# Relative-position attention, then six layers of windowed attention and gated feed-forward

A Trainium2 kernel in Tile, and a series of changes to it. Each change is traced through the code, then its result is given.

`rel_attention` normalises eight batches of 512 tokens, stores them turned in `xt`, and adds the attention result to the residual that `give` writes to `out`. `local_layers` is a generator that `rel_attention` starts and `kernel_body` drains; it runs six layers of windowed rotary attention and gated feed-forward on `xt`. `xt` has channels on partitions: channels 0 to 63 hold token s in column s, channels 64 to 127 hold it in column s + 1, with column 0 zeroed. In the last layer `finish` turns `xt` back through PSUM, adds it to `res`, which was loaded from `out`, and stores the sum. Rotating tile pools hold the buffers, and the framework derives semaphores from each tile's access history, while the TensorE order of the attention part is fixed by `tc.manual_schedule`.

## The inputs

The reference program's inputs, by name, type and shape:

~~~text
L0_attn_x: float32 [8, 512, 128]
L0_attn_W_q: float32 [128, 128]
L0_attn_b_q: float32 [128]
L0_attn_W_k: float32 [128, 128]
L0_attn_b_k: float32 [128]
L0_attn_W_v: float32 [128, 128]
L0_attn_b_v: float32 [128]
L0_attn_W_o: float32 [128, 128]
L0_attn_b_o: float32 [128]
L0_attn_rel_k_table: float32 [5, 8]
L0_attn_rel_v_table: float32 [5, 8]
L0_ffn_Wqkv: float32 [6, 128, 3072]
L0_ffn_q_scale: float32 [6, 64]
L0_ffn_k_scale: float32 [6, 64]
L0_ffn_Wo: float32 [6, 1024, 128]
L0_ffn_ln_g: float32 [6, 128]
L0_ffn_ln_b: float32 [6, 128]
L0_ffn_W1: float32 [6, 128, 682]
L0_ffn_b1: float32 [6, 682]
L0_ffn_W2: float32 [6, 341, 128]
L0_ffn_b2: float32 [6, 128]
~~~

## The kernel

This version passes the check below. Parts that the changes do not touch are left out, as marked.

~~~python
import math
from contextlib import ExitStack
import numpy as np
import concourse.bass as bass
import concourse.tile as tile
from concourse import mybir
from concourse._compat import with_exitstack
from concourse.masks import make_identity
F32 = mybir.dt.float32
F32R = mybir.dt.float32r
BF16 = mybir.dt.bfloat16
I32 = mybir.dt.int32
AF = mybir.ActivationFunctionType
ALU = mybir.AluOpType
AX = mybir.AxisListType
PSUM = bass.MemoryType.PSUM
P = 128
B, S, E = 8, 512, 128
NT = S // P
NEG = -1.0e30
AH, AD = 16, 8
VW = AH * (AD + 1) + 32 - (AD + 1)
INV = 1.0 / math.sqrt(AD)
PSA = (2, 3, 2)
GROUPS = (((0, 1, 2, 3),), ((0, 1), (2, 3)), ((0,), (1,), (2,), (3,)), ((0,), (1,), (2,), (3,)))
RING = 5
LAG = 4
READY = 13
ENG = dict(ou="A", qs="P", ks="P", mask="P", p6=9)
EARLY = ((6 * 44, 8, 9), (8 * 44 + 9, 2, 9))
DEPTH = 6
H, D = 16, 64
INNER = H * D
W = 32
ORDERS = (
    "p0 p1 v0 f s0 w2 + p2 f p3 q0 f f q1 s1 w2 k0 v1 w1 a0 r a1 w1 k1 v2 v3",
    "p0 s0 w2 p1 p2 v0 q0 f p3 f + f q1 s1 w2 k0 v1 w1 a0 r a1 w1 k1 v2 v3 f",
    "p0 p1 s0 w2 v0 v1 f p2 q0 q1 p3 s1 w2 k0 w1 + a0 r a1 w1 k1 v2 v3",
    "p0 p1 s0 w2 v0 f p2 q0 + q1 p3 v1 s1 w2 k0 w1 a0 r a1 w1 k1 v2 v3",
)
AHEAD = {17 - t: ("table", (t,)) for t in range(NT)}
AHEAD |= {28 - 3 * c: ("projection", (c,)) for c in range(4)}
PSB = (2, 6)
VAR = {'Z': '', 'N': '', 'C': '0', 'D': 0, 'hl': 'P', 'xl': 'P', 'fl': 'P', 'v': 'AAAA', 'q': 'AA', 'k': 'AA', 'pr': 'P', 'R5': 0, 'lo2': 'V'}
NW = P // W
QK_SCALE = 8.0
DFF = int(E * 4 * 2 / 3)
FCH = [(c, min(P, DFF - c)) for c in range(0, DFF, P)]
LN_EPS = 1e-5
LATE = ((slice(0, E // 2), 0), (slice(E // 2, E), 1))
RSQRT = float(0x5F3759DF)
def rsqrt(nc, y, x, t, s=None):
    v = nc.vector
    v.tensor_scalar(y.bitcast(I32), x.bitcast(I32), -0.5, RSQRT, ALU.mult, ALU.add)
    v.tensor_mul(t, x, y)
    v.tensor_mul(t, t, y)
    if s is None:
        v.scalar_tensor_tensor(t, t, -10 / 3, t, ALU.add, ALU.mult)
    else:
        v.tensor_scalar_add(s, t, -10 / 3)
        v.tensor_mul(t, t, s)
    v.scalar_tensor_tensor(y, t, 5.0, y, ALU.add, ALU.mult)
    v.tensor_mul(t, x, y)
    v.scalar_tensor_tensor(t, t, -0.5 * (3 / 8) ** 3, y, ALU.mult, ALU.mult)
    v.scalar_tensor_tensor(y, t, 1.5 * (3 / 8), y, ALU.add, ALU.mult)
@with_exitstack
def kernel_body(ctx: ExitStack, tc: tile.TileContext, i: dict, out: bass.AP):
    nc = tc.nc
    const = ctx.enter_context(tc.tile_pool(name="const", bufs=1))
    state = ctx.enter_context(tc.tile_pool(name="state", bufs=1))
    ident = const.tile([P, P], F32, name="ident")
    make_identity(nc, ident)
    ident_b = const.tile([P, P], BF16, name="ident_b")
    nc.vector.tensor_copy(ident_b, ident)
    xt = state.tile([P, B, S + 1], F32, name="xt")
    nc.vector.memset(xt[:, :, 0:1], 0.0)
    spare = {}
    layers = local_layers(tc, i, ident, ident_b, xt, out, spare)
    rel_attention(tc, i, ident, ident_b, xt, out, layers, spare)
    for _ in layers:
        pass
@with_exitstack
def rel_attention(ctx: ExitStack, tc, i, ident, ident_b, xt, out, layers, spare):
    nc = tc.nc
    next(layers)
    cp = ctx.enter_context(tc.tile_pool(name="a_const", bufs=1))
    p2 = ctx.enter_context(tc.tile_pool(name="a_p2", bufs=2))
    p6 = ctx.enter_context(tc.tile_pool(name="a_p6", bufs=ENG["p6"]))
    p9 = ctx.enter_context(tc.tile_pool(name="a_p9", bufs=9))
    ps_e = ctx.enter_context(tc.tile_pool(name="a_e", bufs=PSA[1], space=PSUM))
    ps_t = ctx.enter_context(tc.tile_pool(name="a_t", bufs=PSA[2], space=PSUM))
    ps_o = ctx.enter_context(tc.tile_pool(name="a_o", bufs=1, space=PSUM))
    spare["pool"] = ps_t
    before = ExitStack()
    bp = before.enter_context(tc.tile_pool(name="a_before", bufs=2, side="right"))
    ps_s = before.enter_context(tc.tile_pool(name="a_s", bufs=PSA[0], space=PSUM, side="right"))
    work = {}
    def rows(x, b):
        return x[b].rearrange("(t p) e -> p t e", p=P)
    def fetch(b):
        x = bp.tile([P, NT, E], F32, name="a_x", bufs=1)
        nc.sync.dma_start(out=x, in_=rows(i["x"], b))
        work[b] = {"x": x, "own": [], "v": [], "kv": [], "q": [], "p": {}}
    def fetch_again(b):
        x = work[b]["x"] = p2.tile([P, NT, E], F32, name="a_res", bufs=1)
        nc.sync.dma_start(out=x, in_=rows(i["x"], b))
        nc.gpsimd.tensor_add(x, x, bias["o"].unsqueeze(1).to_broadcast([P, NT, E]))
    fetch(0)
    weights = cp.tile([P, 4 * E], F32, name="a_weights")
    nc.scalar.dma_start(out=weights, in_=i["a_weights"])
    wqkv, wo = weights[:, : 3 * E], weights[:, 3 * E :]
    given = p2.tile([P, 4 * E + 6 * AD], F32, name="a_biases", tag="a_held", bufs=1)
    nc.sync.dma_start(out=given, in_=i["a_biases"].partition_broadcast(P))
    bias = {n: given[:, k * E : (k + 1) * E] for k, n in enumerate("qkvo")}
    for k, n in enumerate(("k0", "k1", "k2", "v0", "v1", "v2")):
        bias[n] = bp.tile([P, E], F32, name=f"a_bias_{n}", bufs=1)
        nc.gpsimd.tensor_add(
            bias[n].rearrange("p (h d) -> p h d", d=AD),
            bias[n[0]].rearrange("p (h d) -> p h d", d=AD),
            given[:, 4 * E + k * AD : 4 * E + (k + 1) * AD]
            .unsqueeze(1)
            .to_broadcast([P, AH, AD]),
        )
    masks = p2.tile([P, 2 * (P + 1) + 1], F32, name="a_masks", tag="a_res", bufs=1)
    nc.scalar.dma_start(out=masks, in_=i["a_masks"])
    mask_b = bp.tile([P, P + 1], BF16, name="a_mask_b", bufs=1)
    nc.gpsimd.tensor_copy(mask_b, masks[:, : P + 1])
    mask = bp.tile([P, S], F32, name="a_mask", bufs=1)
    nc.gpsimd.memset(mask, 0.0)
    nc.gpsimd.tensor_copy(mask[:, S - P - 1 :], masks[:, : P + 1])
    first = cp.tile([P, 1], F32, name="a_first")
    nc.gpsimd.tensor_copy(first, masks[:, 2 * (P + 1) :])
    kept = [n % RING for n in range(B * NT - 2, B * NT)]
    qz = [
        (cp if n in kept else bp).tile([P, 4, 4, P], F32R, name=f"a_qz{n}", bufs=1)
        for n in range(RING)
    ]
    kTs = [
        (cp if n == (B - 1) % 2 else bp).tile([P, 4, S], F32R, name=f"a_kT{n}", bufs=1)
# ... lines 140 to 142 left out
    for n in range(2):
        t = bp.tile([P, AH, 32], F32, name=f"a_qs{n}", bufs=1)
        nc.gpsimd.memset(t[:, :, 3 * AD :], 0.0)
        qs.append(t)
    for n in range(2):
        t = bp.tile([P, AH, 32], F32, name=f"a_ks{n}", bufs=1)
        nc.gpsimd.memset(t[:, :, 3 * AD :], 0.0)
        nc.gpsimd.memset(t[:, :, 3 * AD : 3 * AD + 2], 1.0)
        ks.append(t)
    vs = [cp.tile([P, NT, VW], F32, name=f"a_v{n}") for n in range(2)]
    for n in "qo":
        kept = cp.tile([P, E], F32, name=f"a_bias_{n}")
        nc.gpsimd.tensor_copy(kept, bias[n])
        bias[n] = kept
    xT = bp.tile([P, S + 1], F32, name="a_xT", bufs=1)
    nc.gpsimd.memset(xT[:, 0:1], 0.0)
    zero = bp.tile([P, 1], F32, name="a_zero", bufs=1)
    nc.gpsimd.memset(zero, 0.0)
    def clear(n):
        for g in range(4):
            rows_of_g = qz[n][:, g].rearrange("p j q -> p (j q)")
            if n == 1:
                nc.scalar.copy(rows_of_g, zero.to_broadcast([P, S]))
                continue
            engine = nc.vector if n == 0 and g % 2 else nc.gpsimd
            engine.memset(rows_of_g.bitcast(F32), 0.0)
    def clear_values():
        for v in vs:
            nc.gpsimd.memset(v, 0.0)
            nc.gpsimd.memset(v[:, :, AD : AH * (AD + 1) : AD + 1], 1.0)
    def of_head(v, t):
        return v[:, t, : AH * (AD + 1)].rearrange("p (h d) -> p h d", d=AD + 1)[:, :, 0:AD]
    def heads(t):
        return t.rearrange("p (h d) -> p h d", d=AD)
    def wide(t):
        return t.unsqueeze(2).to_broadcast([P, AH, AD])
    def twice(t):
        return heads(t).unsqueeze(2).to_broadcast([P, AH, 2, AD])
    def turn(src):
        tr = ps_t.tile([P, 4, P], F32, name="a_turn_ps", tag="t")
        for g in range(4):
            nc.tensor.transpose(
                tr[:, g, :], src[:, 4 * g : 4 * g + 4, :].rearrange("p h r -> p (h r)"), ident
            )
        return tr
    def norm(b):
        x = work[b]["x"]
        bn = bp.tile([P, NT, 6], F32, name="a_bn")
        mv = bp.tile([P, NT, 2], F32, name="a_mv")
        for t in range(NT):
            nc.vector.bn_stats(bn[:, t, :], x[:, t, :])
            nc.vector.bn_aggr(mv[:, t, :], bn[:, t, :])
        var = bp.tile([P, NT], F32, name="a_var")
        nc.vector.tensor_scalar_add(var, mv[:, :, 1], LN_EPS)
        rstd = bp.tile([P, NT], F32, name="a_rstd")
        rsqrt(nc, rstd, var, bp.tile([P, NT], F32, name="a_rt"))
        for t in range(NT):
            nc.vector.tensor_scalar(
                x[:, t, :], x[:, t, :], mv[:, t, 0:1], rstd[:, t : t + 1], ALU.subtract, ALU.mult
            )
    def turn_x(b):
        tr = ps_t.tile([P, NT, P], F32, name="a_xn_ps", tag="t")
        for t in range(NT):
            nc.tensor.transpose(tr[:, t, :], work[b]["x"][:, t, :], ident)
        nc.scalar.copy(xT[:, 1 : S + 1], tr.rearrange("p t q -> p (t q)"))
        for r, c in LATE:
            nc.scalar.copy(xt[r, b, c : c + S], tr[r])
    def project(b, t):
        w = work[b]
        ps = ps_t.tile([P, 3, E], F32, name="a_tok_ps", tag="t")
        nc.tensor.matmul(
            ps.rearrange("p a e -> p (a e)"),
            lhsT=xT[:, 1 + t * P : 1 + (t + 1) * P],
            rhs=wqkv,
            start=True,
            stop=True,
        )
        ps1 = ps_t.tile([P, 2, E], F32, name="a_tok1_ps", tag="t")
        nc.tensor.matmul(
            ps1.rearrange("p a e -> p (a e)"),
            lhsT=xT[:, t * P : (t + 1) * P],
            rhs=wqkv[:, E:],
            start=True,
            stop=True,
        )
        q = bp.tile([P, E], F32, name="a_q")
        nc.vector.tensor_add(q, ps[:, 0, :], bias["q"])
        k0 = bp.tile([P, E], F32, name="a_k0", bufs=1)
        nc.vector.tensor_add(k0, ps[:, 1, :], bias["k0"])
        kv = bp.tile([P, 2, E], F32, name="a_kv", bufs=4)
        nc.scalar.copy(kv, ps[:, 1:3, :])
        kv1 = bp.tile([P, 2, E], F32, name="a_kv1", bufs=4)
# ... lines 235 to 244 left out
    def own(b, t):
        w = work[b]
        q, (kv, kv1) = w["q"][t], w["kv"][t]
        k1 = bp.tile([P, E], F32, name="a_k1", tag="a_k1", bufs=1)
        k2 = bp.tile([P, E], F32, name="a_k2", bufs=1)
        nc.gpsimd.tensor_add(k1, kv1[:, 0, :], bias["k1"])
        nc.gpsimd.tensor_add(k2, kv[:, 0, :], bias["k2"])
        s = p9.tile([P, 3, AH], F32, name="a_s", bufs=12)
# ... lines 253 to 259 left out
    def rows_of(b, t):
        return qz[(NT * b + t) % RING]
    def turn_q(b, t):
        q = bp.tile([P, 4, P], F32, name="a_qT", bufs=1)
        nc.scalar.copy(q.bitcast(F32R), turn(qs[t % 2]))
        for j in range(4):
            r = slice(32 * j, 32 * j + 32)
            nc.sync.dma_start(
                out=rows_of(b, t)[r, :, j, :].bitcast(F32), in_=q[r]
            )
    def turn_k(b, t):
        w = work[b]
        if t == 0:
            w["kT"] = kTs[b % 2]
        nc.scalar.copy(w["kT"][:, :, t * P : (t + 1) * P], turn(ks[t % 2]))
    def maxima(b, t, g):
# ... lines 276 to 281 left out
        for j in range(0, 4, m):
            sc = ps_s.tile([P, S], F32, name="a_sc_ps")
            sc = sc[:, : m * n].rearrange("p (a k) -> p a k", a=m)
            if m > 1:
                nc.tensor.matmul(
                    sc[:, :, first_key:],
                    lhsT=ident_b,
                    rhs=mask_b[:, P + 1 - width :].unsqueeze(1).to_broadcast([P, m, width]),
                    start=True,
                    stop=False,
                    skip_group_check=True,
                )
            for a in range(m):
                nc.tensor.matmul(
                    sc[:, a, :],
                    lhsT=rows_of(b, t)[:, g, j + a, :],
                    rhs=w["kT"][:, g, :n],
                    start=m == 1,
                    stop=a == m - 1,
                    skip_group_check=True,
                )
            h = 4 * g + j
            if m > 1:
                nc.vector.reduce_max(s[:, 0, h : h + m], sc, axis=AX.X)
            else:
                nc.vector.tensor_tensor_reduce(
                    out=sc[:, 0, :],
                    in0=sc[:, 0, :],
                    in1=mask[:, S - n :],
                    scale=1.0,
# ... lines 312 to 315 left out
                )
            yield
    def take_off(b, t):
        w = work[b]
        s = w["own"][t]
        nm = bp.tile([P, AH], F32, name="a_nm")
        nc.vector.tensor_reduce(
            nm, s.rearrange("p a h -> p h a"), AX.X, ALU.max, negate=True
        )
        parts = w["parts"] = bp.tile([P, 4, 2, 4], F32, name="a_parts")
# ... lines 326 to 329 left out
        s = s[:, 1:3, :]
        nc.gpsimd.tensor_add(s, s, nm.unsqueeze(1).to_broadcast([P, 2, AH]))
        nc.scalar.activation(s, s, AF.Exp, scale=INV)
    def turn_maxima(b, t):
        tr = ps_t.tile([32, P], F32, name="a_nm_ps", tag="t")
        nc.tensor.transpose(tr, work[b]["parts"].rearrange("p j r g -> p (j r g)"), ident)
        nmT = bp.tile([32, P], F32, name="a_nmT")
        nc.scalar.copy(nmT.bitcast(F32R), tr)
        for j in range(4):
            r = 32 * j + 3 * AD
            nc.sync.dma_start(
                out=rows_of(b, t)[r : r + 2, :, j, :].bitcast(F32),
                in_=nmT[8 * j : 8 * j + 8, :],
            )
    def value(b, t):
        w = work[b]
        kv, kv1 = w["kv"][t]
        nc.gpsimd.tensor_add(of_head(vs[b % 2], t), heads(kv[:, 1, :]), heads(bias["v0"]))
        v = p9.tile([P, E], F32, name="a_vo")
        v1 = bp.tile([P, E], F32, name="a_v1", tag="a_k1", bufs=1)
        s = w["own"][t]
        nc.gpsimd.tensor_add(v, kv1[:, 1, :], bias["v1"])
        nc.gpsimd.tensor_add(v1, kv[:, 1, :], bias["v2"])
        nc.gpsimd.tensor_mul(heads(v), heads(v), wide(s[:, 1, :]))
# ... lines 354 to 357 left out
    def exponentials(b, t, g, c):
        w = work[b]
        ps = ps_e.tile([P, 4, P], F32, name="a_st_ps")
# ... lines 361 to 367 left out
        pr = w["p"][t, g, c] = p6.tile([P, 4, P], F32, name="a_p")
# ... lines 369 to 380 left out
    def product(b, t, groups):
        w = work[b]
        if groups[0] == 0:
            w["o"] = ps_o.tile([P, 4, P], F32, name="a_o_ps")
# ... lines 385 to 398 left out
        if groups[-1] == 3:
            w["sum"] = p2.tile([P, 4, P], F32, name="a_ou")
            nc.scalar.copy(w["sum"], o)
    def join(b, t):
        w = work[b]
        s, v = w["own"][t], w["v"][t]
        tr = ps_t.tile([P, 4, P], F32, name="a_ou_ps", tag="t")
        for g in range(4):
            nc.tensor.transpose(tr[:, g, :], w["sum"][:, g, :], ident)
        got = tr.rearrange("p g (h d) -> p (g h) d", d=32)
        rs = p2.tile([P, AH], F32, name="a_rs")
        nc.vector.tensor_add(rs, got[:, :, AD], s[:, 0, :])
        nc.vector.reciprocal(rs, rs)
        nc.vector.tensor_add(heads(v), got[:, :, 0:AD], heads(v))
        nc.gpsimd.tensor_mul(heads(v), heads(v), wide(rs))
    def turn_joined(b):
        w = work[b]
        tr = ps_t.tile([P, NT, P], F32, name="a_oT_ps", tag="t")
        for t in range(NT):
            nc.tensor.transpose(tr[:, t, :], w["v"][t], ident)
        w["oT"] = p2.tile([P, NT, P], F32, name="a_oT", tag="a_held", bufs=1)
        nc.scalar.copy(w["oT"], tr)
    def give(b):
        w = work.pop(b)
        y = ps_t.tile([P, NT, E], F32, name="a_y_ps", tag="t")
        for t in range(NT):
            nc.tensor.matmul(y[:, t, :], lhsT=w["oT"][:, t, :], rhs=wo, start=True, stop=True)
        x = w["x"]
        nc.vector.tensor_add(x, x, y)
        nc.sync.dma_start(out=rows(out, b), in_=x)
# ... lines 429 to 431 left out
    def at(u, step, *args):
        due.setdefault(u, []).append((step, args))
# ... lines 434 to 469 left out
    def maxima_of(b):
        for t in range(NT):
            for g in range(4):
                yield from maxima(b, t, g)
    maxs = iter(())
    with tc.manual_schedule(engines={nc.tensor.engine}):
        for u in range(min(due), max(due) + 1):
# ... lines 477 to 486 left out
            for step, args in todo:
                if step is not product:
                    step(*args)
def local_layers(tc, i, ident, ident_b, xt, out, spare):
    with ExitStack() as ctx:
        yield from steps_of_layers(ctx, tc, i, ident, ident_b, xt, out, spare)
def steps_of_layers(ctx, tc, i, ident, ident_b, xt, out, spare):
    nc = tc.nc
    def pool(name, bufs, **kw):
        return ctx.enter_context(tc.tile_pool(name=name, bufs=bufs, reuse_waits="tile", **kw))
# ... lines 497 to 500 left out
    def eng(c):
        return nc.gpsimd if c == "P" else nc.vector
    def ecopy(c):
        return nc.scalar.copy if c == "A" else nc.vector.tensor_copy
    def in_turn(step):
        ins = step.ins
        if "any" in last:
            tc.add_manual_dep(
                ins,
                last["any"].name,
                mybir.DependencyInfo(mybir.DependencyClass.NoSync, mybir.DependencyReason.DATA),
                reason="one table at a time",
            )
        last["any"] = ins
    def split(hi, lo, x, lo_engine=None):
        nc.scalar.copy(hi, x)
        (lo_engine or nc.vector).tensor_sub(lo, x, hi.bitcast(F32))
    def root_tile(n):
        x = spare["pool"].tile([P, 2, n], F32, name="root_ps", tag=spare.get("tag", "t"))
        return x[:, 0], x[:, 1]
    def product(ps, lhs, rhs):
        (ah, al), (bh, bl) = lhs, rhs
        nc.tensor.matmul(ps, lhsT=ah, rhs=bh, start=True, stop=False)
        nc.tensor.matmul(ps, lhsT=ah, rhs=bl, start=False, stop=False)
        nc.tensor.matmul(ps, lhsT=al, rhs=bh, start=False, stop=True)
    def load(l):
        w = {}
        w["1"] = [p2.tile([P, 2 * DFF], F32R, name=f"w1_{k}", bufs=1) for k in ("hi", "lo")]
        for c in range(0, 2 * DFF, DFF):
            raw = wp.tile([P, DFF], F32, name="w1", tag="raw", bufs=2)
            nc.sync.dma_start(out=raw, in_=i["W1"][l, :, c : c + DFF])
            split(*(x[:, c : c + DFF] for x in w["1"]), raw)
        if VAR["D"]:
            raw = wp.tile([P, len(FCH), E], F32, name="w2", tag="raw", bufs=2)
        else:
            raw = w["2f"] = p2.tile([P, len(FCH), E], F32, name="w2", bufs=1)
        if VAR["D"]: w["2"] = [p2.tile([P, len(FCH), E], F32R, name=f"w2_{k}", bufs=1) for k in ("hi", "lo")]
# ... lines 538 to 541 left out
        w["g"] = p2.tile([P, 3], F32, name="wg")
        for n, k in enumerate(("ln_g", "ln_b", "b2")):
            nc.sync.dma_start(out=w["g"][:, n : n + 1], in_=i[k][l].unsqueeze(1))
        w["b1"] = p2.tile([P, 2, len(FCH)], F32, name="wb1")
# ... lines 546 to 552 left out
    def load_scales(l):
        sc = by_turns[l % 2].tile([P, 4, D], F32, name="wsc")
        nc.sync.dma_start(
            out=sc.rearrange("p a d -> p (a d)"), in_=i["scales"][l].partition_broadcast(P)
        )
        return sc
    def load_table(l, t):
        if t == 0:
            scales[l] = load_scales(l)
        rot = by_turns[l % 2].tile([P, 4, D], F32, name=f"wrot{t}")
        nc.sync.dma_start(out=rot, in_=i["trig"][:, :, t])
        nc.gpsimd.tensor_mul(rot, rot, scales[l])
        tables[l, t] = rot
    def load_projection(l, c):
        raw = wp.tile([P, 512], F32, name="wqk_raw", tag="raw", bufs=2)
        nc.sync.dma_start(out=raw, in_=i["Wqk"][l, c])
        hi = by_turns[l % 2].tile([P, 512], F32R, name=f"wqk_hi{c}")
        lo = by_turns[l % 2].tile([P, 512], F32R, name=f"wqk_lo{c}")
        split(hi, lo, raw)
        projections.setdefault((l, c // 2), []).append((hi, lo))
    def load_values(l):
        joint[l] = []
        for m in range(2):
            wv = wp.tile([P, 2, 2, P], F32, name="wv_raw", tag="raw", bufs=2)
            nc.sync.dma_start(out=wv, in_=i["WvT"][l, m])
            wo = wp.tile([P, 2, 2, E], F32, name="wo_raw", tag="raw", bufs=2)
# ... lines 579 to 581 left out
            hi = w3p.tile([P, 2, 4, E], F32R, name="wvo_hi")
            lo = w3p.tile([P, 2, 4, E], F32R, name="wvo_lo")
# ... lines 584 to 586 left out
            banks = [
                spare["pool"].tile([P, 2, 2, P], F32, name="wvo_ps", tag=spare.get("tag", "t"))
                for _ in range(2)
            ]
            for j in range(2):
                for g in range(2):
                    for p, ps in enumerate(banks):
                        r = slice(D * p, D * p + D)
                        nc.tensor.matmul(
                            ps[:, j, g, :],
                            lhsT=wv[r, j, g, :],
                            rhs=wo[r, j, g, :],
                            start=True,
                            stop=True,
                        )
            for p, ps in enumerate(banks):
                split(hi[:, :, 2 * p : 2 * p + 2, :], lo[:, :, 2 * p : 2 * p + 2, :], ps)
            yield
            yield
    def shifted(b):
        hi = pq.tile([P, S], F32R, name="xs_hi")
        lo = pq.tile([P, S], F32R, name="xs_lo")
        split(hi, lo, xt[:, b, 0:S], eng(VAR["xl"]))
        return hi, lo
    def halves(xs, t):
        return [x[:, t * P : (t + 1) * P] for x in xs]
    def project(n, c):
        part, a = divmod(c, 2)
        l, b, t = tiles[n]
        if c == 0:
            ready[n] = {"ss": pq.tile([P, 2, H], F32, name="ss")}
        if a == 0:
            ready[n][part] = [
                pq.tile([P, H, 2, D // 2], F32, name="q", bufs=4),
                pq.tile([P, H, 2, D // 2], F32, name="rot", bufs=2),
                pq.tile([P, 2, H, D // 2], F32, name="sq"),
# ... lines 623 to 628 left out
        def wide(x):
            return x.unsqueeze(1).to_broadcast([P, H, D // 2])
        ps = spare["qk"].tile([P, H, D // 2], F32, name="qk_ps", tag=spare.get("tag", "qk"))
        product(ps.rearrange("p h d -> p (h d)"), halves(xs, t), w[a])
        nc.vector.tensor_mul(q[:, :, a], ps, wide(cos[:, a, :]))
        nc.vector.tensor_mul(v[:, :, 1 - a], ps, wide(sin[:, 1 - a, :]))
        nc.scalar.activation(sq[:, a], ps, AF.Square)
        if a == 0:
            return
        nc.gpsimd.tensor_add(q, q, v)
        if str(part) in VAR["C"]:
            nc.gpsimd.tensor_add(sq[:, 0], sq[:, 0], sq[:, 1])
            nc.vector.tensor_reduce(ss[:, part, :], sq[:, 0], AX.X, ALU.add)
        else:
            nc.vector.tensor_reduce(
                ss[:, part, :], sq.rearrange("p a h d -> p h a d"), AX.XY, ALU.add
            )
        ready[n][part] = q.rearrange("p h a d -> p h (a d)")
    def normalise(n):
        ss = ready[n]["ss"]
        x, t = root_tile(2 * H)
        r = pq.tile([P, 2, H], F32, name="rn")
        nc.vector.tensor_scalar_max(x, ss.rearrange("p m h -> p (m h)"), 1e-24)
        rsqrt(nc, r.rearrange("p m h -> p (m h)"), x, t, pq.tile([P, 2 * H], F32, name="rn_s"))
        for m in range(2):
            q = ready[n][m]
            nc.gpsimd.tensor_mul(q, q, r[:, m, :].unsqueeze(2).to_broadcast([P, H, D]))
    def turn_q(n, c):
        if c == 0:
            turned[n] = {"q": p2.tile([P, H // 2, P], F32, name="qT")}
        turn(ready[n][0], c, turned[n]["q"], "q")
    def turn_k(n, c):
        t = tiles[n][2]
        turned[n]["k"] = keys[:, :, t * P : W + (t + 1) * P]
        turn(ready[n][1], c, turned[n]["k"][:, :, W : W + P], "k")
        if c == 1:
            del ready[n]
    def turn(q, c, dst, what):
        tr = ps_x.tile([P, 4, P], F32, name="qkT_ps", tag="x")
        for m in range(4):
            hp = 4 * c + m
            nc.tensor.transpose(
                tr[:, m, :], q[:, 2 * hp : 2 * hp + 2, :].rearrange("p h d -> p (h d)"), ident
            )
        ecopy(VAR[what][c])(dst[:, 4 * c : 4 * c + 4, :], tr)
    def scores(n, g):
        t = tiles[n][2]
        if g == 0:
            probs[n] = {
                "pr": p2.tile([P, 2, 2, NW, 2 * W], F32, name="pr", bufs=1),
                "mx": p2.tile([P, 2, 2, NW], F32, name="mx"),
                "sm": p2.tile([P, 2 * 2 * NW], F32, name="sm"),
            }
        pr, mx, sm = (probs[n][k] for k in ("pr", "mx", "sm"))
        qT, kT = turned[n]["q"], turned[n]["k"]
        mask = masks[:, 0 if t == 0 else 1].rearrange("p w k -> p (w k)")
        banks = [ps_sc.tile([P, NW, 2 * W], F32, name="sc_ps") for _ in range(2)]
        for ps in banks:
            nc.tensor.matmul(
                ps.rearrange("p w k -> p (w k)"),
                lhsT=ident_b,
                rhs=mask,
                start=True,
                stop=False,
                skip_group_check=True,
            )
        for w in range(NW):
            for j in range(4):
                for p, ps in enumerate(banks):
                    r = slice(D * p, D * p + D)
                    nc.tensor.matmul(
# ... lines 700 to 725 left out
        pT = p2.tile([P, 2, 2, NW, 2, W], F32, name="pT", bufs=1)
# ... lines 727 to 730 left out
    def values(n, j):
        l, b, t = tiles[n]
        if j == 0:
            valued[n] = [vp.tile([P, 2, 2, E], F32, name="vw") for _ in range(NW)]
        ps = ps_x.tile([P, 512], F32, name="v_ps", tag="x")
        product(ps, halves(streams[l, b], t), joint[l][j])
        v = p3.tile([P, 512], F32, name="v")
# ... lines 738 to 743 left out
    def attend(n, p):
        t, pT = tiles[n][2], probs[n]
        if p == 0:
            attended[n] = ps_x.tile([P, E], F32, name="y_ps", tag="x")
# ... lines 748 to 765 left out
        ys = p2.tile([P, E], F32, name="ys")
        nc.scalar.copy(ys, y)
        attended[n] = ys
    def add(n):
        l, b, t = tiles[n]
        yT = ps_x.tile([P, P], F32, name="yT_ps", tag="x")
        nc.tensor.transpose(yT, attended.pop(n), ident)
        for r, c in LATE:
            at = xt[r, b, c + t * P : c + (t + 1) * P]
            nc.vector.tensor_add(at, at, yT[r])
    def feed_forward(l, b, w):
        if l == DEPTH - 1:
            res = wp.tile([P, NT, E], F32, name="res", tag="raw", bufs=2)
            nc.sync.dma_start(out=res, in_=token_rows(b))
        xs = p1.tile([P, S], F32, name="fx")
        hi = p1.tile([P, S], F32R, name="fx_hi")
        lo = p1.tile([P, S], F32R, name="fx_lo", tag="fx_lo")
        split(hi, lo, xt[:, b, 0:S], eng(VAR["fl"]))
        yield
        mean = ps_x.tile([P, S], F32, name="mean_ps", tag="x")
# ... lines 786 to 788 left out
        sq = p1.tile([P, S], F32, name="fsq", tag="fx_lo")
        nc.scalar.activation(sq, xs, AF.Square)
        yield
        var = ps_x.tile([P, NT], F32, name="var_ps", tag="x")
# ... lines 793 to 802 left out
        rstd = p1.tile([P, NT], F32, name="rstd")
        rsqrt(nc, rstd, ve, vt, p1.tile([P, NT], F32, name="rstd_s"))
        parts = [p1.tile([P, NT], F32R, name=f"rstd_{n}") for n in ("hi", "lo")]
# ... lines 806 to 808 left out
        dg = [p3.tile([P, NT, P], F32R, name="dg", tag="h", bufs=3) for _ in range(2)]
# ... lines 810 to 815 left out
        wide = ps_x.tile([P, S], F32, name="rstd_ps", tag="x")
        for n in range(2):
            nc.tensor.matmul(
                wide,
                lhsT=ones,
# ... lines 821 to 823 left out
            )
        gain, bias = w["g"][:, 0:1], w["g"][:, 1:2]
        nc.vector.scalar_tensor_tensor(xs, xs, gain, wide, ALU.mult, ALU.mult)
        hi = p1.tile([P, S], F32R, name="fx_hi")
        lo = p1.tile([P, S], F32R, name="fx_lo", tag="fx_lo")
        nc.scalar.activation(hi, xs, AF.Identity, bias=bias)
        nc.vector.scalar_tensor_tensor(lo, xs, bias, hi.bitcast(F32), ALU.add, ALU.subtract)
        yield
        gates = []
        for n, (c, m) in enumerate(FCH):
            gate = ps_x.tile([P, S], F32, name="gate_ps", tag="x")
            product(gate[:m], [x[:, DFF + c : DFF + c + m] for x in w["1"]], (hi, lo))
            gates.append(gate)
        hidden = []
        for n, (c, m) in enumerate(FCH):
            h = p3.tile([P, S], F32, name="h", bufs=3)
            in_turn(
                nc.scalar.activation(
                    h[:m], gates[n][:m], AF.Gelu, bias=w["b1"][:m, 1, n : n + 1]
                ),
            )
            hidden.append(h)
        for n, (c, m) in enumerate(FCH):
            yield
            h = hidden[n]
            val = ps_x.tile([P, S], F32, name="val_ps", tag="x")
            product(val[:m], [x[:, c : c + m] for x in w["1"]], (hi, lo))
# ... lines 851 to 853 left out
            if not VAR["D"]:
                continue
            hh = p1.tile([P, S], F32R, name="hh", tag=("fx", "fsq", "fx_hi")[n])
            hl = p3.tile([P, S], F32R, name="hl", tag="h", bufs=4)
            split(hh[:m], hl[:m], h[:m], eng(VAR["hl"]))
            hidden[n] = (hh, hl)
        yield
        y = ps_x.tile([P, S], F32, name="f_ps", tag="x")
        for n, (c, m) in enumerate(() if VAR["D"] else FCH):
            nc.tensor.matmul(y, lhsT=w["2f"][:m, n, :], rhs=hidden[n][:m], start=n == 0, stop=n == len(FCH) - 1)
        for n, (c, m) in enumerate(FCH if VAR["D"] else ()):
            for k, (x, z) in enumerate(((0, 0), (0, 1), (1, 0))):
                nc.tensor.matmul(
                    y,
                    lhsT=w["2"][x][:m, n, :],
                    rhs=hidden[n][z][:m],
                    start=(n == 0 and k == 0),
                    stop=(n == len(FCH) - 1 and k == 2),
                )
        for r, c in LATE:
            at = xt[r, b, c : c + S]
            nc.vector.scalar_tensor_tensor(at, y[r], w["g"][r, 2:3], at, ALU.add, ALU.add)
        if l == DEPTH - 1:
            yield
            finish(b, res)
    def token_rows(b):
        return out[b].rearrange("(t p) e -> p t e", p=P)
    def finish(b, res):
        for r, c in LATE:
            tr = ps_x.tile([P, NT, E // 2], F32, name="fin_ps", tag="x")
            for t in range(NT):
                nc.tensor.transpose(
                    tr[:, t], xt[r, b, c + t * P : c + (t + 1) * P], ident[r, r]
                )
            nc.vector.tensor_add(res[:, :, r], res[:, :, r], tr)
        nc.sync.dma_start(out=token_rows(b), in_=res)
    tiles = [(l, b, t) for l in range(DEPTH) for b in range(B) for t in range(NT)]
    weights, scales, tables, projections, joint, streams = {}, {}, {}, {}, {}, {}
    by_turns = [w1p]
    ready, turned, probs, valued, attended = {}, {}, {}, {}, {}
    feeding, making = iter(()), iter(())
    def have(n):
        return 0 <= n < len(tiles)
    yield
    yield from load_values(0)
    for t in range(NT):
        load_table(0, t)
    yield
    for c in range(4):
        load_projection(0, c)
        if c % 2:
            yield
    first = ExitStack()
    spare["qk"] = first.enter_context(
        tc.tile_pool(name="b_qk", bufs=2, reuse_waits="tile", space=PSUM, side="right")
    )
    pq = pool("b_pq", 2, side="right")
    streams[0, 0] = shifted(0)
    yield
    for n in range(2):
        for c in range(4):
            project(n, c)
            if c == 3:
                normalise(n)
            yield
    by_turns.append(pool("b_w2", 1))
    cp = pool("b_const", 1)
    p1 = pool("b_p1", 1)
    p2 = pool("b_p2", 2)
    p3 = pool("b_p3", 3)
    vp = pool("b_vw", 9)
    first.close()
    ps_sc = pool("b_sc", PSB[0], space=PSUM)
    ps_x = pool("b_x", PSB[1], space=PSUM)
    spare.update(pool=ps_x, qk=ps_x, tag="x")
    mask_f = p1.tile([P, 2, NW, 2 * W], F32, name="mask_f", tag="fx_lo")
    nc.sync.dma_start(out=mask_f, in_=i["b_mask"])
    masks = cp.tile([P, 2, NW, 2 * W], BF16, name="masks")
    nc.vector.tensor_copy(masks, mask_f)
    keys = cp.tile([P, H // 2, W + S], F32, name="kT")
    nc.vector.memset(keys[:, :, 0:W], 0.0)
    ones = cp.tile([P, P], F32R, name="ones")
    nc.vector.memset(ones.bitcast(F32), 1.0)
    mean_w = cp.tile([P, 1], F32, name="mean_w")
# ... lines 938 to 984 left out
def _constants():
# ... lines 986 to 1008 left out
    b_mask = np.where(np.stack([start, band], 1), f(NEG), f(0.0)).astype(f)
    return trig, b_mask
def kernel(**inputs):
    import concourse.bacc as _bacc
    from concourse.bass_utils import run_bass_kernel_spmd as _run
    given = {k: np.ascontiguousarray(v) for k, v in inputs.items()}
    def side(*names):
        return np.concatenate([given[f"L0_attn_{n}"] for n in names], -1)
    trig, b_mask = _constants()
    q, k = np.arange(P)[:, None], np.arange(-1, P)[None, :]
    masked = [k > q - 2, q > np.arange(P + 1)[None, :] - 2, q == 0]
    arrays = {
        "x": given["L0_attn_x"],
        "a_weights": side("W_q", "W_k", "W_v", "W_o"),
        "a_biases": np.concatenate(
            [side("b_q", "b_k", "b_v", "b_o")]
            + [given[f"L0_attn_rel_{n}_table"][:3].reshape(-1) for n in "kv"]
        ),
        "a_masks": np.where(np.concatenate(masked, 1), np.float32(NEG), np.float32(0.0)),
        "trig": np.ascontiguousarray(trig),
        "b_mask": np.ascontiguousarray(b_mask),
    }
    for n in ("ln_g", "ln_b", "W1", "b1", "W2", "b2"):
        arrays[n] = given[f"L0_ffn_{n}"]
    scales = [given[f"L0_ffn_{n}_scale"] for n in "qk"]
    arrays["scales"] = np.concatenate(
        [x for s in scales for x in (s, s[:, D // 2 :], s[:, : D // 2])], -1
    )
    wqkv = given["L0_ffn_Wqkv"]
    qk = wqkv[:, :, : 2 * INNER].reshape(DEPTH, E, 2, H, 2, D // 2)
    arrays["Wqk"] = np.ascontiguousarray(
        qk.transpose(0, 2, 4, 1, 3, 5).reshape(DEPTH, 4, E, INNER // 2)
    )
    wv = wqkv[:, :, 2 * INNER :].reshape(DEPTH, E, 2, 2, 2, 2, D)
    arrays["WvT"] = np.ascontiguousarray(
        wv.transpose(0, 3, 5, 6, 4, 2, 1).reshape(DEPTH, 2, P, 2, 2, E)
    )
    wo = given["L0_ffn_Wo"].reshape(DEPTH, 2, 2, 2, 2, D, E)
    arrays["Wo"] = np.ascontiguousarray(
        wo.transpose(0, 2, 4, 5, 3, 1, 6).reshape(DEPTH, 2, P, 2, 2, E)
    )
    nc = _bacc.Bacc("TRN2", target_bir_lowering=False, num_devices=1)
    feeds, args = {}, {}
    for n, a in arrays.items():
        feeds[f"in_{n}"] = a
        args[n] = nc.dram_tensor(
            f"in_{n}", a.shape, mybir.dt.from_np(a.dtype), kind="ExternalInput"
        ).ap()
    out = nc.dram_tensor("out_0", (B, S, E), F32, kind="ExternalOutput").ap()
    with tile.TileContext(nc, schedule_with_timeline_sim=True) as tc:
        kernel_body(tc, args, out)
    r = _run(nc, [feeds], core_ids=[0])
    return r.results[0]["out_0"]
~~~

## The check

Each version is built for the chip and then run in the instruction-level simulator with its race detector on. The run must end, and the outputs must be finite and agree with the reference within bounds. A version can fail by a data race (a PSUM bank conflict among them), a semaphore race, a deadlock, NaN or inf, wrong values, a read of memory that it has not written, or a refusal by the build. The simulator fills memory that was never written with NaN and refuses most reads of bytes that still belong to an earlier tile. Tile gives a tile its slot at its first write; tiles of one tag take their slots in the order in which the code first writes them, while other ready work may be reordered; a deadlock over slots is found when the kernel is built.

## Change 1, to the kernel above

~~~diff
--- before.py
+++ after.py
@@ -161,11 +161,10 @@
     def clear(n):
         for g in range(4):
             rows_of_g = qz[n][:, g].rearrange("p j q -> p (j q)")
-            if n == 1:
+            if n:
                 nc.scalar.copy(rows_of_g, zero.to_broadcast([P, S]))
-                continue
-            engine = nc.vector if n == 0 and g % 2 else nc.gpsimd
-            engine.memset(rows_of_g.bitcast(F32), 0.0)
+            else:
+                nc.vector.memset(rows_of_g.bitcast(F32), 0.0)
     def clear_values():
         for v in vs:
             nc.gpsimd.memset(v, 0.0)
@@ -185,12 +184,20 @@
                 tr[:, g, :], src[:, 4 * g : 4 * g + 4, :].rearrange("p h r -> p (h r)"), ident
             )
         return tr
+    latest = {}
     def norm(b):
         x = work[b]["x"]
         bn = bp.tile([P, NT, 6], F32, name="a_bn")
         mv = bp.tile([P, NT, 2], F32, name="a_mv")
         for t in range(NT):
-            nc.vector.bn_stats(bn[:, t, :], x[:, t, :])
+            stats = nc.vector.bn_stats(bn[:, t, :], x[:, t, :])
+            if t == 0 and latest:
+                tc.add_manual_dep(
+                    stats.ins,
+                    latest["maxima"].ins.name,
+                    mybir.DependencyInfo(mybir.DependencyClass.NoSync, mybir.DependencyReason.DATA),
+                    reason="maxima first",
+                )
             nc.vector.bn_aggr(mv[:, t, :], bn[:, t, :])
         var = bp.tile([P, NT], F32, name="a_var")
         nc.vector.tensor_scalar_add(var, mv[:, :, 1], LN_EPS)
@@ -302,9 +309,9 @@
                 )
             h = 4 * g + j
             if m > 1:
-                nc.vector.reduce_max(s[:, 0, h : h + m], sc, axis=AX.X)
+                latest["maxima"] = nc.vector.reduce_max(s[:, 0, h : h + m], sc, axis=AX.X)
             else:
-                nc.vector.tensor_tensor_reduce(
+                latest["maxima"] = nc.vector.tensor_tensor_reduce(
                     out=sc[:, 0, :],
                     in0=sc[:, 0, :],
                     in1=mask[:, S - n :],
@@ -635,7 +642,8 @@
         nc.scalar.activation(sq[:, a], ps, AF.Square)
         if a == 0:
             return
-        nc.gpsimd.tensor_add(q, q, v)
+        adds = nc.vector if n < 2 else nc.gpsimd
+        adds.tensor_add(q, q, v)
         if str(part) in VAR["C"]:
             nc.gpsimd.tensor_add(sq[:, 0], sq[:, 0], sq[:, 1])
             nc.vector.tensor_reduce(ss[:, part, :], sq[:, 0], AX.X, ALU.add)
@@ -652,7 +660,8 @@
         rsqrt(nc, r.rearrange("p m h -> p (m h)"), x, t, pq.tile([P, 2 * H], F32, name="rn_s"))
         for m in range(2):
             q = ready[n][m]
-            nc.gpsimd.tensor_mul(q, q, r[:, m, :].unsqueeze(2).to_broadcast([P, H, D]))
+            scales_by = nc.vector if n < 2 else nc.gpsimd
+            scales_by.tensor_mul(q, q, r[:, m, :].unsqueeze(2).to_broadcast([P, H, D]))
     def turn_q(n, c):
         if c == 0:
             turned[n] = {"q": p2.tile([P, H // 2, P], F32, name="qT")}
~~~

The change moves the clearing of `qz` and the first two tiles' rotary adds and scalings to other engines, and orders `norm` behind the newest maximum with a NoSync edge. Two things are to be checked: whether every edge from `stats` to `latest["maxima"]` points to an instruction that can run earlier, and whether `zero` is written before each `nc.scalar.copy` in `clear` reads it.

`latest` starts empty, and `if t == 0 and latest:` draws no edge while it is empty. Both branches of `maxima` store the instruction they have just created, so the target of every edge is traced before `stats`. An instruction takes its data dependencies from accesses traced before it, and the two slots of `a_sc_ps` (`PSA[0]` is 2) are freed by reads of older scores, so no maximum waits for a later `stats`. Both ends sit on `nc.vector`, one in-order queue, and the NoSync edge only fixes their order there. All edges point backwards and close no circle.

`zero` is a tile of its own with `bufs=1`, and `nc.gpsimd.memset(zero, 0.0)` stands above `def clear`, so every call is traced after it. The framework makes the ScalarE reads wait for that GpSimd write. The broadcast gives S = 512 elements, the 4 × 128 of `rows_of_g`, and g = 0 to 3 covers the whole tile. The rotary adds and scalings keep their SBUF operands, which are tracked on VectorE as on GpSimd.

Verdict: it passes the check.

Result: the version passed the check.

## Change 2, on top of change 1

~~~diff
--- before.py
+++ after.py
@@ -109,7 +109,7 @@
     weights = cp.tile([P, 4 * E], F32, name="a_weights")
     nc.scalar.dma_start(out=weights, in_=i["a_weights"])
     wqkv, wo = weights[:, : 3 * E], weights[:, 3 * E :]
-    given = p2.tile([P, 4 * E + 6 * AD], F32, name="a_biases", tag="a_held", bufs=1)
+    given = p2.tile([P, 5 * E + 6 * AD], F32, name="a_biases", tag="a_held", bufs=1)
     nc.sync.dma_start(out=given, in_=i["a_biases"].partition_broadcast(P))
     bias = {n: given[:, k * E : (k + 1) * E] for k, n in enumerate("qkvo")}
     for k, n in enumerate(("k0", "k1", "k2", "v0", "v1", "v2")):
@@ -150,10 +150,10 @@
         nc.gpsimd.memset(t[:, :, 3 * AD : 3 * AD + 2], 1.0)
         ks.append(t)
     vs = [cp.tile([P, NT, VW], F32, name=f"a_v{n}") for n in range(2)]
-    for n in "qo":
-        kept = cp.tile([P, E], F32, name=f"a_bias_{n}")
-        nc.gpsimd.tensor_copy(kept, bias[n])
-        bias[n] = kept
+    kept = {n: cp.tile([P, E], F32, name=f"a_bias_{n}") for n in "qo"}
+    nc.gpsimd.tensor_copy(kept["q"], bias["q"])
+    nc.gpsimd.tensor_add(kept["o"], bias["o"], given[:, 4 * E + 6 * AD :])
+    bias |= kept
     xT = bp.tile([P, S + 1], F32, name="a_xT", bufs=1)
     nc.gpsimd.memset(xT[:, 0:1], 0.0)
     zero = bp.tile([P, 1], F32, name="a_zero", bufs=1)
@@ -867,6 +867,9 @@
             split(hh[:m], hl[:m], h[:m], eng(VAR["hl"]))
             hidden[n] = (hh, hl)
         yield
+        if l == DEPTH - 1:
+            finish(b, hidden, w["2f"], res)
+            return
         y = ps_x.tile([P, S], F32, name="f_ps", tag="x")
         for n, (c, m) in enumerate(() if VAR["D"] else FCH):
             nc.tensor.matmul(y, lhsT=w["2f"][:m, n, :], rhs=hidden[n][:m], start=n == 0, stop=n == len(FCH) - 1)
@@ -882,19 +885,30 @@
         for r, c in LATE:
             at = xt[r, b, c : c + S]
             nc.vector.scalar_tensor_tensor(at, y[r], w["g"][r, 2:3], at, ALU.add, ALU.add)
-        if l == DEPTH - 1:
-            yield
-            finish(b, res)
     def token_rows(b):
         return out[b].rearrange("(t p) e -> p t e", p=P)
-    def finish(b, res):
-        for r, c in LATE:
-            tr = ps_x.tile([P, NT, E // 2], F32, name="fin_ps", tag="x")
-            for t in range(NT):
-                nc.tensor.transpose(
-                    tr[:, t], xt[r, b, c + t * P : c + (t + 1) * P], ident[r, r]
+    def finish(b, hidden, w, res):
+        y = ps_x.tile([P, NT, E], F32, name="fin_ps", tag="x")
+        for t in range(NT):
+            for n, (c, m) in enumerate(FCH):
+                nc.tensor.matmul(
+                    y[:, t, :],
+                    lhsT=hidden[n][:m, t * P : (t + 1) * P],
+                    rhs=w[:m, n, :],
+                    start=n == 0,
+                    stop=False,
+                    skip_group_check=True,
                 )
-            nc.vector.tensor_add(res[:, :, r], res[:, :, r], tr)
+            for r, c in LATE:
+                nc.tensor.matmul(
+                    y[:, t, r],
+                    lhsT=xt[r, b, c + t * P : c + (t + 1) * P],
+                    rhs=ident[r, r],
+                    start=False,
+                    stop=True,
+                    skip_group_check=True,
+                )
+        nc.vector.tensor_add(res, res, y)
         nc.sync.dma_start(out=token_rows(b), in_=res)
     tiles = [(l, b, t) for l in range(DEPTH) for b in range(B) for t in range(NT)]
     weights, scales, tables, projections, joint, streams = {}, {}, {}, {}, {}, {}
@@ -1032,6 +1046,7 @@
         "a_biases": np.concatenate(
             [side("b_q", "b_k", "b_v", "b_o")]
             + [given[f"L0_attn_rel_{n}_table"][:3].reshape(-1) for n in "kv"]
+            + [given["L0_ffn_b2"][-1]]
         ),
         "a_masks": np.where(np.concatenate(masked, 1), np.float32(NEG), np.float32(0.0)),
         "trig": np.ascontiguousarray(trig),
~~~

The change folds the last layer's output product and the turning back of `xt` into one PSUM tile in `finish`, and moves the last `b2` into `bias["o"]`. Two things are to be checked: whether the two `LATE` matmuls, on different partition halves of `xt`, may follow each other into the bank of `y`, and whether the last `b2` reaches `out` exactly once.

`y` holds NT × E = 512 fp32 per partition, 2048 bytes, which is one PSUM bank. The first `LATE` matmul takes `xt[r, ...]` and `ident[r, r]` on partitions 0 to 63, the second takes them on partitions 64 to 127. Each has 128 stationary columns, so each writes all 128 output partitions, the first at columns 0 to 63 of `y[:, t, :]` and the second at 64 to 127. They stand back to back on the TensorE queue with no semaphore between them.

The Trainium skill, on its page "PSUM — Partial Sum Buffer", says that different row tiles may not access one bank at the same time and that software must keep them apart. Row tiles of the array run concurrently, and disjoint columns do not help, because the unit is bank × quadrant. The pair collides already at t = 0.

The bias is in order. `given` and its source are both 688 wide, `fetch_again` adds `kept["o"]` once, and `feed_forward` returns before adding `w["g"][r, 2:3]`. The sums are right on paper, but the two writes into `y` race.

Verdict: it fails with a data race.

Result: the version failed with a data race.

~~~text
PsumBankConflict: PSUM bank conflict (core 0): PE WRITE(fin_ps_55826) and the earlier PE WRITE(fin_ps_55826) both use PSUM bank 2, partitions 0-31, and nothing orders them: the earlier instruction is PE instruction #28561 and engine PE is only synchronized with PE instructions through #28505. PSUM collision: two Tensor Engine matmuls from different row tiles (stationary operands at SBUF partitions 0 and 64, tiling mode 64x128) write the same PSUM bank quadrant (partitions 0-127 and 0-127) without ordering. The PE array runs different row tiles of one tiling mode concurrently; on trn2 this is NRT error 1004 (PSUM_COLLISION) at 4 or more fp32 columns per matmul and silently wrong sums at 1-2 columns. Order the two with a semaphore wait, or put them on different banks. (neuron-cc's scheduler fences such pairs, in a pass concourse does not run; Tile serializes the accesses to each PSUM bank.)
[cut]
~~~

## Change 3, to the kernel above

~~~diff
--- before.py
+++ after.py
@@ -858,6 +858,9 @@
             split(hh[:m], hl[:m], h[:m], eng(VAR["hl"]))
             hidden[n] = (hh, hl)
         yield
+        if l == DEPTH - 1:
+            finish(b, hidden, w["2f"], res)
+            return
         y = ps_x.tile([P, S], F32, name="f_ps", tag="x")
         for n, (c, m) in enumerate(() if VAR["D"] else FCH):
             nc.tensor.matmul(y, lhsT=w["2f"][:m, n, :], rhs=hidden[n][:m], start=n == 0, stop=n == len(FCH) - 1)
@@ -873,19 +876,30 @@
         for r, c in LATE:
             at = xt[r, b, c : c + S]
             nc.vector.scalar_tensor_tensor(at, y[r], w["g"][r, 2:3], at, ALU.add, ALU.add)
-        if l == DEPTH - 1:
-            yield
-            finish(b, res)
     def token_rows(b):
         return out[b].rearrange("(t p) e -> p t e", p=P)
-    def finish(b, res):
-        for r, c in LATE:
-            tr = ps_x.tile([P, NT, E // 2], F32, name="fin_ps", tag="x")
-            for t in range(NT):
-                nc.tensor.transpose(
-                    tr[:, t], xt[r, b, c + t * P : c + (t + 1) * P], ident[r, r]
+    def finish(b, hidden, w, res):
+        y = ps_x.tile([P, NT, E], F32, name="fin_ps", tag="x")
+        for t in range(NT):
+            for n, (c, m) in enumerate(FCH):
+                nc.tensor.matmul(
+                    y[:, t, :],
+                    lhsT=hidden[n][:m, t * P : (t + 1) * P],
+                    rhs=w[:m, n, :],
+                    start=n == 0,
+                    stop=False,
+                    skip_group_check=True,
                 )
-            nc.vector.tensor_add(res[:, :, r], res[:, :, r], tr)
+            for r, c in LATE:
+                nc.tensor.matmul(
+                    y[:, t, r],
+                    lhsT=xt[:, b, c + t * P : c + (t + 1) * P],
+                    rhs=ident[:, r],
+                    start=False,
+                    stop=True,
+                    skip_group_check=True,
+                )
+        nc.vector.tensor_add(res, res, y)
         nc.sync.dma_start(out=token_rows(b), in_=res)
     tiles = [(l, b, t) for l in range(DEPTH) for b in range(B) for t in range(NT)]
     weights, scales, tables, projections, joint, streams = {}, {}, {}, {}, {}, {}
~~~

The change makes the last layer accumulate its output product and full-height matmuls of `xt` against columns of `ident` into one PSUM tile in `finish`. Two things are to be checked: whether every element of `xt[:, b, c + t * P : c + (t + 1) * P]` has been written for both values of `c`, and whether the last layer's `b2` still reaches `out`.

`xt` has S + 1 = 513 columns. `kernel_body` zeroes column 0 on all partitions. `turn_x`, `add` and `feed_forward` write through `LATE`: partitions 0 to 63 at columns 0 to 511, partitions 64 to 127 at columns 1 to 512. No printed line writes column 512 of partitions 0 to 63.

The new `lhsT` spans all 128 partitions. With c = 0 it reads columns 0 to 511, which are all written, the upper column 0 by the memset. With c = 1 and t = 3 it reads columns 385 to 512, so 64 partitions deliver a word that nobody wrote. The zeros in `ident[:, r]` do not remove it, since NaN times zero is NaN. The read of `xt` is refused at this matmul; a chip would take whatever the bytes hold.

A second fault follows. The last layer returns before `w["g"][r, 2:3]` is added, and `bias["o"]` is unchanged, so that layer's `b2` is missing from `out`. Values are compared only after the run, so the unwritten read is met first.

Verdict: it reads memory that it has not written, or goes out of bounds.

Result: the version read memory that it had not written, or went out of bounds.

~~~text
RuntimeError: Attempt to read data for sbuf tensor xt_68 (id: 8) accessed memory that's partially uninitialized
~~~

## Change 4, on top of change 1

~~~diff
--- before.py
+++ after.py
@@ -109,7 +109,7 @@
     weights = cp.tile([P, 4 * E], F32, name="a_weights")
     nc.scalar.dma_start(out=weights, in_=i["a_weights"])
     wqkv, wo = weights[:, : 3 * E], weights[:, 3 * E :]
-    given = p2.tile([P, 4 * E + 6 * AD], F32, name="a_biases", tag="a_held", bufs=1)
+    given = p2.tile([P, 5 * E + 6 * AD], F32, name="a_biases", tag="a_held", bufs=1)
     nc.sync.dma_start(out=given, in_=i["a_biases"].partition_broadcast(P))
     bias = {n: given[:, k * E : (k + 1) * E] for k, n in enumerate("qkvo")}
     for k, n in enumerate(("k0", "k1", "k2", "v0", "v1", "v2")):
@@ -150,10 +150,10 @@
         nc.gpsimd.memset(t[:, :, 3 * AD : 3 * AD + 2], 1.0)
         ks.append(t)
     vs = [cp.tile([P, NT, VW], F32, name=f"a_v{n}") for n in range(2)]
-    for n in "qo":
-        kept = cp.tile([P, E], F32, name=f"a_bias_{n}")
-        nc.gpsimd.tensor_copy(kept, bias[n])
-        bias[n] = kept
+    kept = {n: cp.tile([P, E], F32, name=f"a_bias_{n}") for n in "qo"}
+    nc.gpsimd.tensor_copy(kept["q"], bias["q"])
+    nc.gpsimd.tensor_add(kept["o"], bias["o"], given[:, 4 * E + 6 * AD :])
+    bias |= kept
     xT = bp.tile([P, S + 1], F32, name="a_xT", bufs=1)
     nc.gpsimd.memset(xT[:, 0:1], 0.0)
     zero = bp.tile([P, 1], F32, name="a_zero", bufs=1)
@@ -867,6 +867,9 @@
             split(hh[:m], hl[:m], h[:m], eng(VAR["hl"]))
             hidden[n] = (hh, hl)
         yield
+        if l == DEPTH - 1:
+            finish(b, hidden, w["2f"], res)
+            return
         y = ps_x.tile([P, S], F32, name="f_ps", tag="x")
         for n, (c, m) in enumerate(() if VAR["D"] else FCH):
             nc.tensor.matmul(y, lhsT=w["2f"][:m, n, :], rhs=hidden[n][:m], start=n == 0, stop=n == len(FCH) - 1)
@@ -882,19 +885,33 @@
         for r, c in LATE:
             at = xt[r, b, c : c + S]
             nc.vector.scalar_tensor_tensor(at, y[r], w["g"][r, 2:3], at, ALU.add, ALU.add)
-        if l == DEPTH - 1:
-            yield
-            finish(b, res)
     def token_rows(b):
         return out[b].rearrange("(t p) e -> p t e", p=P)
-    def finish(b, res):
-        for r, c in LATE:
-            tr = ps_x.tile([P, NT, E // 2], F32, name="fin_ps", tag="x")
+    def finish(b, hidden, w, res):
+        y = ps_x.tile([P, NT, E], F32, name="fin_ps", tag="x")
+        for n, (c, m) in enumerate(FCH):
             for t in range(NT):
-                nc.tensor.transpose(
-                    tr[:, t], xt[r, b, c + t * P : c + (t + 1) * P], ident[r, r]
+                nc.tensor.matmul(
+                    y[:, t, :],
+                    lhsT=hidden[n][:m, t * P : (t + 1) * P],
+                    rhs=w[:m, n, :],
+                    start=n == 0,
+                    stop=n == len(FCH) - 1,
+                    skip_group_check=True,
                 )
-            nc.vector.tensor_add(res[:, :, r], res[:, :, r], tr)
+            if n == len(FCH) - 1:
+                break
+            r, c = LATE[n]
+            for t in range(NT):
+                nc.tensor.matmul(
+                    y[:, t, r],
+                    lhsT=xt[r, b, c + t * P : c + (t + 1) * P],
+                    rhs=ident[r, r],
+                    start=False,
+                    stop=False,
+                    skip_group_check=True,
+                )
+        nc.vector.tensor_add(res, res, y)
         nc.sync.dma_start(out=token_rows(b), in_=res)
     tiles = [(l, b, t) for l in range(DEPTH) for b in range(B) for t in range(NT)]
     weights, scales, tables, projections, joint, streams = {}, {}, {}, {}, {}, {}
@@ -1032,6 +1049,7 @@
         "a_biases": np.concatenate(
             [side("b_q", "b_k", "b_v", "b_o")]
             + [given[f"L0_attn_rel_{n}_table"][:3].reshape(-1) for n in "kv"]
+            + [given["L0_ffn_b2"][-1]]
         ),
         "a_masks": np.where(np.concatenate(masked, 1), np.float32(NEG), np.float32(0.0)),
         "trig": np.ascontiguousarray(trig),
~~~

The change accumulates the last layer's output product and the `xt` halves in one PSUM tile in `finish`, with chunks outside and tiles inside, and moves the last `b2` into `bias["o"]`. Two things are to be checked: whether the last `b2` enters `out` exactly once, and whether each `y[:, t, :]` keeps its partial sum while the other `t` issue matmuls with `start=n == 0`.

`given` has 5 × 128 + 48 = 688 columns, and its source concatenates 512 + 48 + 128. `kept["o"]` takes in columns 560 to 687, `fetch_again` adds it to `x`, and `feed_forward` returns before `w["g"][r, 2:3]`. The last `b2` enters `out` once.

`y` is 512 fp32 per partition, one bank. At n = 0 four matmuls with `start=True` go to t = 0 to 3, and each clears the written-bits of the whole bank. Only the columns of t = 3 stay marked, so the next matmuls overwrite chunk 0 in tiles 0 to 2. That shows only when outputs are compared.

The run breaks sooner. At n = 0 `LATE[0]` takes rows 0 to 63, at n = 1 `LATE[1]` takes rows 64 to 127. Both write all 128 partitions of the same bank, 64 columns each. The chunk 1 matmuls between them carry no semaphore wait for an earlier write into `y`, and two row tiles in one bank are what the Trainium skill ("PSUM — Partial Sum Buffer") leaves to software to synchronise. The race on `y` is met first.

Verdict: it fails with a data race.

Result: the version failed with a data race.

~~~text
PsumBankConflict: PSUM bank conflict (core 0): PE WRITE(fin_ps_55826) and the earlier PE WRITE(fin_ps_55826) both use PSUM bank 2, partitions 0-31, and nothing orders them: the earlier instruction is PE instruction #28565 and engine PE is only synchronized with PE instructions through #28505. PSUM collision: two Tensor Engine matmuls from different row tiles (stationary operands at SBUF partitions 0 and 64, tiling mode 64x128) write the same PSUM bank quadrant (partitions 0-127 and 0-127) without ordering. The PE array runs different row tiles of one tiling mode concurrently; on trn2 this is NRT error 1004 (PSUM_COLLISION) at 4 or more fp32 columns per matmul and silently wrong sums at 1-2 columns. Order the two with a semaphore wait, or put them on different banks. (neuron-cc's scheduler fences such pairs, in a pass concourse does not run; Tile serializes the accesses to each PSUM bank.)
[cut]
~~~

## Change 5, on top of change 1

~~~diff
--- before.py
+++ after.py
@@ -74,6 +74,7 @@
     nc.vector.tensor_copy(ident_b, ident)
     xt = state.tile([P, B, S + 1], F32, name="xt")
     nc.vector.memset(xt[:, :, 0:1], 0.0)
+    nc.vector.memset(xt[: E // 2, :, S:], 0.0)
     spare = {}
     layers = local_layers(tc, i, ident, ident_b, xt, out, spare)
     rel_attention(tc, i, ident, ident_b, xt, out, layers, spare)
@@ -109,8 +110,10 @@
     weights = cp.tile([P, 4 * E], F32, name="a_weights")
     nc.scalar.dma_start(out=weights, in_=i["a_weights"])
     wqkv, wo = weights[:, : 3 * E], weights[:, 3 * E :]
-    given = p2.tile([P, 4 * E + 6 * AD], F32, name="a_biases", tag="a_held", bufs=1)
-    nc.sync.dma_start(out=given, in_=i["a_biases"].partition_broadcast(P))
+    given = p2.tile([P, 5 * E + 6 * AD], F32, name="a_biases", tag="a_held", bufs=1)
+    size = 4 * E + 6 * AD
+    nc.sync.dma_start(out=given[:, :size], in_=i["a_biases"].partition_broadcast(P))
+    nc.sync.dma_start(out=given[:, size:], in_=i["b2"][DEPTH - 1].partition_broadcast(P))
     bias = {n: given[:, k * E : (k + 1) * E] for k, n in enumerate("qkvo")}
     for k, n in enumerate(("k0", "k1", "k2", "v0", "v1", "v2")):
         bias[n] = bp.tile([P, E], F32, name=f"a_bias_{n}", bufs=1)
@@ -150,10 +153,10 @@
         nc.gpsimd.memset(t[:, :, 3 * AD : 3 * AD + 2], 1.0)
         ks.append(t)
     vs = [cp.tile([P, NT, VW], F32, name=f"a_v{n}") for n in range(2)]
-    for n in "qo":
-        kept = cp.tile([P, E], F32, name=f"a_bias_{n}")
-        nc.gpsimd.tensor_copy(kept, bias[n])
-        bias[n] = kept
+    kept = {n: cp.tile([P, E], F32, name=f"a_bias_{n}") for n in "qo"}
+    nc.gpsimd.tensor_copy(kept["q"], bias["q"])
+    nc.gpsimd.tensor_add(kept["o"], bias["o"], given[:, size:])
+    bias |= kept
     xT = bp.tile([P, S + 1], F32, name="a_xT", bufs=1)
     nc.gpsimd.memset(xT[:, 0:1], 0.0)
     zero = bp.tile([P, 1], F32, name="a_zero", bufs=1)
@@ -867,6 +870,9 @@
             split(hh[:m], hl[:m], h[:m], eng(VAR["hl"]))
             hidden[n] = (hh, hl)
         yield
+        if l == DEPTH - 1:
+            finish(b, hidden, w["2f"], res)
+            return
         y = ps_x.tile([P, S], F32, name="f_ps", tag="x")
         for n, (c, m) in enumerate(() if VAR["D"] else FCH):
             nc.tensor.matmul(y, lhsT=w["2f"][:m, n, :], rhs=hidden[n][:m], start=n == 0, stop=n == len(FCH) - 1)
@@ -882,19 +888,30 @@
         for r, c in LATE:
             at = xt[r, b, c : c + S]
             nc.vector.scalar_tensor_tensor(at, y[r], w["g"][r, 2:3], at, ALU.add, ALU.add)
-        if l == DEPTH - 1:
-            yield
-            finish(b, res)
     def token_rows(b):
         return out[b].rearrange("(t p) e -> p t e", p=P)
-    def finish(b, res):
-        for r, c in LATE:
-            tr = ps_x.tile([P, NT, E // 2], F32, name="fin_ps", tag="x")
-            for t in range(NT):
-                nc.tensor.transpose(
-                    tr[:, t], xt[r, b, c + t * P : c + (t + 1) * P], ident[r, r]
+    def finish(b, hidden, w, res):
+        y = ps_x.tile([P, NT, E], F32, name="fin_ps", tag="x")
+        for t in range(NT):
+            for n, (c, m) in enumerate(FCH):
+                nc.tensor.matmul(
+                    y[:, t, :],
+                    lhsT=hidden[n][:m, t * P : (t + 1) * P],
+                    rhs=w[:m, n, :],
+                    start=n == 0,
+                    stop=False,
+                    skip_group_check=True,
                 )
-            nc.vector.tensor_add(res[:, :, r], res[:, :, r], tr)
+            for r, c in LATE:
+                nc.tensor.matmul(
+                    y[:, t, r],
+                    lhsT=xt[:, b, c + t * P : c + (t + 1) * P],
+                    rhs=ident[:, r],
+                    start=False,
+                    stop=True,
+                    skip_group_check=True,
+                )
+        nc.vector.tensor_add(res, res, y)
         nc.sync.dma_start(out=token_rows(b), in_=res)
     tiles = [(l, b, t) for l in range(DEPTH) for b in range(B) for t in range(NT)]
     weights, scales, tables, projections, joint, streams = {}, {}, {}, {}, {}, {}
~~~

The change accumulates the last layer's product and full-height `xt` matmuls in one PSUM tile, zeroes the last column of `xt`'s lower half, and adds the last `b2` through `given`. Two things are to be checked: whether every `xt` element read in `finish` is finite and the unwanted half meets zeros of `ident`, and whether `kept["o"]` carries the last `b2` into `out` exactly once.

`turn_x` fills partitions 0 to 63 at columns 0 to 511 and partitions 64 to 127 at columns 1 to 512. The two memsets fill column 0 everywhere and column 512 of the lower half, so all 513 columns hold finite values. With c = 0 the rows 64 to 127 of `ident[:, 0:64]` are zero, with c = 1 the rows 0 to 63 of `ident[:, 64:128]` are, so the unwanted half adds 0.

Each `lhsT` of `xt` has all 128 rows, and the chunks have 128, 128 and 85 rows from partition 0, so no two row tiles meet in the one bank of `y`. With t outside, `start=n == 0` clears the bank's written-bits only when tiles before t are complete; their data stay. Within t, chunks 1 and 2 and both `LATE` matmuls find set bits and add.

The second DMA puts the 128 values of `i["b2"][DEPTH - 1]` into columns 560 to 687. `kept["o"]` adds them, `fetch_again` adds `kept["o"]` to `x`, and `give` writes `out`, from which `res` is loaded. `feed_forward` returns before `w["g"][r, 2:3]`, so `b2` counts once.

Verdict: it passes the check.

Result: the version passed the check.

## Change 6, on top of change 5

~~~diff
--- before.py
+++ after.py
@@ -892,8 +892,8 @@
         return out[b].rearrange("(t p) e -> p t e", p=P)
     def finish(b, hidden, w, res):
         y = ps_x.tile([P, NT, E], F32, name="fin_ps", tag="x")
-        for t in range(NT):
-            for n, (c, m) in enumerate(FCH):
+        for n, (c, m) in enumerate(FCH):
+            for t in range(NT):
                 nc.tensor.matmul(
                     y[:, t, :],
                     lhsT=hidden[n][:m, t * P : (t + 1) * P],
~~~

The change swaps the two loops around the hidden-layer matmuls in `finish`, so that chunks run outside and tiles inside. Two things are to be checked: whether the `LATE` matmuls still add `xt` once for every `t`, and whether each `y[:, t, :]` keeps its partial sum across the `start=n == 0` matmuls of the other tiles in the same bank.

The loop `for r, c in LATE:` keeps its indentation, so it now belongs to the body of `for n, (c, m) in enumerate(FCH):` and runs after the inner loop over `t` has ended. There `t` is 3. DFF = 341 gives three chunks, so `y[:, 3, r]` receives each half of `xt` three times, and `y[:, 0, :]` to `y[:, 2, :]` receive none.

`y` is 4 × 128 fp32, exactly one bank. At n = 0 the matmuls for t = 0, 1, 2, 3 all carry `start=True`. By the Trainium skill's page "PSUM — Partial Sum Buffer" such a matmul clears the written-bits of the whole bank, not the data. After t = 3 only its 128 columns are marked. At n = 1 the matmuls for t = 0 to 2 find clear bits and overwrite chunk 0; chunk 2 then adds.

Tiles 0 to 2 end as chunk 1 plus chunk 2 without `xt`, and tile 3 as all chunks plus three times `xt`. Every element is written and all `lhsT` start at partition 0, so the run ends, with wrong values in all four tiles.

Verdict: it gives wrong values.

Result: the version gave wrong values.

~~~text
output 0 (8, 512, 128): relative error 1.189e+00 (under 2e-2 is asked for); farthest at (5, 421, 96): 75.71624755859375 for 27.49774742126465
~~~

## Change 7, on top of change 5

~~~diff
--- before.py
+++ after.py
@@ -899,10 +899,13 @@
                     lhsT=hidden[n][:m, t * P : (t + 1) * P],
                     rhs=w[:m, n, :],
                     start=n == 0,
-                    stop=False,
+                    stop=n == len(FCH) - 1,
                     skip_group_check=True,
                 )
-            for r, c in LATE:
+            if n == len(FCH) - 1:
+                break
+            r, c = LATE[n]
+            for t in range(NT):
                 nc.tensor.matmul(
                     y[:, t, r],
                     lhsT=xt[:, b, c + t * P : c + (t + 1) * P],
~~~

The change sets `stop` on the last chunk in `finish`, and replaces the loop over `LATE` by a conditional `break`, a choice of `LATE[n]` and a loop over `t`. Two things are to be checked: whether every `y[:, t, :]` is written before `nc.vector.tensor_add(res, res, y)` reads it, and whether both halves of `xt` are added to every `t`.

The new `if n == len(FCH) - 1:` stands at the indentation of `for n, (c, m) in enumerate(FCH):`, inside the outer `for t in range(NT):` and after the chunk loop. FCH has three entries, so `n` is 2 when the chunk loop ends, and the condition is true in the first trip. The `break` leaves the outer loop at t = 0. Only `y[:, 0, :]` has been written, 128 of the 512 fp32 columns.

`nc.vector.tensor_add(res, res, y)` reads all 512. `y` takes one of the six slots of tag `"x"` in `ps_x`, which `finish` shares with the PSUM tiles of projections, values and feed-forward of the layers. Columns 128 to 511 still belong to an earlier tile of that slot, because `y` never wrote them. The simulator refuses that read; a chip would add stale sums to `res`.

The second place fails too. `r, c = LATE[n]` and its loop are never reached, so no half of `xt` enters any tile. That would show only in the compared outputs, after the refused read of `y`.

Verdict: it reads memory that it has not written, or goes out of bounds.

Result: the version read memory that it had not written, or went out of bounds.

~~~text
RuntimeError: Attempt to read data for psum tensor fin_ps_55828 (id: 4624) accessed memory that's potentially conflicting with
  - v_ps_55717 (line 747, id: 4616)
~~~
